# A change to a kernel

A Trainium2 kernel in Tile for eight cores. Each change is traced through the code before it is run; then its result is given, and at the end why.

## The inputs

From the reference program:

~~~python
kernel_name = 'mk_adaln_ffn_d1_seqx_r2_ff45a4'
~~~

The reference program's inputs, by name, type and shape, before any split over the cores:

~~~text
x: bfloat16 [32, 128, 2048]
cond_128: bfloat16 [32, 128]
fside_S_0: bfloat16 [128]
L0_cond_weight: bfloat16 [128, 32, 9]
L0_cond_c_weight: bfloat16 [128, 128]
L0_ffn_gate: bfloat16 [8, 16]
L0_ffn_kernel: bfloat16 [2048, 2048]
L0_ffn_bias: bfloat16 [2048]
L0_ffn_lora_A: bfloat16 [16, 32, 2048]
L0_ffn_lora_B: bfloat16 [16, 2048, 32]
L0_ffn_lora_A_shared: bfloat16 [32, 2048]
L0_ffn_lora_B_shared: bfloat16 [2048, 32]
~~~

## The kernel

This version passes the check below.

~~~python
from contextlib import ExitStack
from itertools import zip_longest
import ml_dtypes
import numpy as np
import concourse.bass as bass
import concourse.tile as tile
from concourse import mybir
from concourse.libnrt import PhysicalAddress, logical_to_physical_core_id
from concourse.masks import make_identity
from concourse.replica_groups import get_dma_mask_from_physical
BF16 = mybir.dt.bfloat16
F32 = mybir.dt.float32
ADD = mybir.AluOpType.add
MULT = mybir.AluOpType.mult
ENG = mybir.EngineType
GROUPS = [list(range(8))]
def input_shard_spec():
    every = ("core_a", "core_b", "hbm")
    return {
        "x": (every, None, None),
        "cond_128": (every, None),
        "L0_ffn_lora_A": (None, every, None),
        "L0_ffn_lora_B": (None, every, None),
    }
def _route(arm):
    rank = arm.logical % 8
    first = arm.logical - rank
    phys = [logical_to_physical_core_id(first + r, arm.node_id_4) for r in range(8)]
    pa = PhysicalAddress.from_phys(phys[0], node_id=arm.node_id_4)
    return rank, pa, [get_dma_mask_from_physical(p, phys[0]) for p in phys]
def kernel(tc, ins, outs):
    nc = tc.nc
    x = ins["x"]
    out = outs[0]
    NB, L, CB = 4, 2048, 4
    diag = np.zeros((128, 16), np.float32)
    for p in range(128):
        diag[p, p % 8] = 1.0
        diag[p, 8 + p // 64 * 4 + p % 4] = 1.0
    diag_d = nc.inline_tensor(diag, name="lora_diag")
    spread = np.zeros((16, 256), np.float32)
    for a in range(16):
        spread[a, 8 * a : 8 * a + 8] = 1.0
        for h in range(2):
            spread[a, 128 + 64 * h + 4 * a : 132 + 64 * h + 4 * a] = 1.0
    spread_d = nc.inline_tensor(spread.astype(ml_dtypes.bfloat16), name="lora_spread")
    with (
        ExitStack() as stack,
        tc.sbuf_pool(name="keep", bufs=1) as keep,
        tc.sbuf_pool(name="wpool", bufs=CB) as wpool,
        tc.tile_pool(name="dramp", bufs=1, space=bass.MemoryType.DRAM) as dramp,
    ):
        x_nat = keep.tile([128, NB, L], BF16, name="x_nat")
        hT = keep.tile([128, 16, NB * 128], BF16, name="hT")
        AT = keep.tile([128, 16, 2, 32], BF16, name="AT")
        BT = keep.tile([128, L], BF16, name="BT")
        AxT = keep.tile([128, 2, 128], BF16, name="AxT")
        biasB = keep.tile([128, L], BF16, name="biasB")
        kern = ins["L0_ffn_kernel"][:, :].rearrange("(B b i) m -> b B i m", B=4, b=128)
        wt = [None] * CB
        def load_w(cb, eng, dst):
            loads = [
                eng.dma_start(out=dst[:, B], in_=kern[:, B, :, cb * 512 : (cb + 1) * 512]) for B in range(4)
            ]
            return loads[0]
        def prefetch_w(cb, after):
            wt[cb] = wpool.tile([128, 4, 4, 512], BF16, name="wt")
            first = load_w(cb, nc.sync, wt[cb])
            tc.add_manual_dep(
                first.ins, after.ins.name,
                mybir.DependencyInfo(mybir.DependencyClass.Sync, mybir.DependencyReason.DATA),
                reason="other transfers go first",
            )
        pmain = stack.enter_context(tc.psum_pool(name="pmain", bufs=4))
        ps1 = stack.enter_context(tc.psum_pool(name="ps1", bufs=4))
        def new_acc():
            return pmain.tile([128, 512], F32, name="pm")
        def main_mm(ps, cb, n, k0, k1, lo=0, hi=512, start=False, stop=False):
            mms = [
                nc.tensor.matmul(
                    ps[:, lo:hi],
                    lhsT=hT[:, kt, n * 128 : (n + 1) * 128],
                    rhs=wt[cb][:, kt // 4, 3 - kt % 4, lo:hi],
                    start=start and kt == k0,
                    stop=stop and kt == k1 - 1,
                )
                for kt in range(k0, k1)
            ]
            return mms[0]
        def low_rank(cb, accs, start, stop):
            for ps, n, lo, hi in accs:
                rows = slice(64 * (n % 2), 64 * (n % 2) + 64)
                nc.tensor.matmul(
                    ps[:, lo:hi],
                    lhsT=AxT[rows, n // 2, :],
                    rhs=BT[rows, cb * 512 + lo : cb * 512 + hi],
                    start=start,
                    stop=stop,
                )
        def add_bias(cb, n):
            cols = slice(cb * 512, (cb + 1) * 512)
            nc.vector.tensor_tensor(out=x_nat[:, n, cols], in0=x_nat[:, n, cols], in1=biasB[:, cols], op=ADD)
        def add_x(ps, cb, n, lo=0, hi=512):
            xs = x_nat[:, n, cb * 512 + lo : cb * 512 + hi]
            nc.vector.tensor_tensor(out=xs, in0=ps[:, lo:hi], in1=xs, op=ADD)
        ready = [None] * (CB + 1)
        def prepare(cb):
            if cb == CB:
                return
            accs = []
            for i, (_, n, lo, hi) in enumerate([p for p in pieces if p[0] == cb]):
                ps = (
                    ps1.tile([128, 512], F32, name="ps") if i % 2 else pmain.tile([128, 512], F32, name="pm")
                )
                accs.append((ps, n, lo, hi))
            even = [a for a in accs if a[1] % 2 == 0]
            odd = [a for a in accs if a[1] % 2 == 1]
            order = [a for pair in zip_longest(odd, even) for a in pair if a is not None]
            low_rank(cb, order, True, False)
            ready[cb] = accs
        split = {(CB - 1, n): [0, 256, 512] for n in range(1, NB)}
        pieces = []
        for cb in range(CB):
            for n in range(NB):
                at = split.get((cb, n), [0, 512])
                pieces += [(cb, n, lo, hi) for lo, hi in zip(at, at[1:])]
        units = [(*p, 0, 128) for p in pieces[:-1]] + [(*pieces[-1], r, r + 32) for r in range(0, 128, 32)]
        ov = out[:, :, :].rearrange("(r n) o m -> n o r m", n=NB)
        def deliver(cc, sems, land0, land1, part, late):
            for arm in tc.SwitchCoreId([ENG.Pool, ENG.SP, ENG.Activation], n=256):
                rank, pa, masks = _route(arm)
                if rank == 0:
                    cc.wait_entry_barrier(synchronizes=[land0[:], land1[:]])
                    each = sum(m.bit_count() for m in masks[1:])
                for u, (cb, n, lo, hi, p0, p1) in enumerate(part):
                    land, t = (land0, n) if cb == 0 else (land1, (cb - 1) * NB + n)
                    sem = sems[u]
                    cols = slice(cb * 512 + lo, cb * 512 + hi)
                    if rank != 0:
                        cc.remote_dma(
                            land[p0:p1, t, rank - 1, lo:hi],
                            x_nat[p0:p1, n, cols],
                            remote_sem=sem,
                            pid=pa.pnc,
                            routing_id=pa.rid,
                            dma_engine_mask=masks[rank],
                        )
                        continue
                    left = len(part) - u
                    store = nc.gpsimd if left > late else (nc.scalar if left % 2 else nc.sync)
                    if p0 == 0:
                        nc.gpsimd.dma_start(out=ov[n][:, 0, cols], in_=x_nat[:, n, cols])
                    cc.wait_inc(sem, each, acquire=[land[p0:p1, t, :, lo:hi]])
                    store.dma_start(out=ov[n][p0:p1, 1:8, cols], in_=land[p0:p1, t, :, lo:hi])
        def compute(cb):
            for i, (ps, n, lo, hi) in enumerate(ready[cb]):
                if lo == 0:
                    add_bias(cb, n)
                half = 8 if i == len(ready[cb]) - 1 else 16
                main_mm(ps, cb, n, 0, half, lo, hi, stop=half == 16)
                if half < 16:
                    prepare(cb + 1)
                    main_mm(ps, cb, n, half, 16, lo, hi, stop=True)
                add_x(ps, cb, n, lo, hi)
        with (
            tc.sbuf_pool(name="p1", bufs=1) as p1,
            ExitStack() as open_here,
        ):
            open_here.enter_context(
                tc.manual_schedule(engines={ENG.PE, ENG.Activation, ENG.DVE, ENG.SP, ENG.Pool})
            )
            XS = 1056
            w_sb = p1.tile([128, 32, 9], BF16, name="w_sb")
            nc.sync.dma_start(out=w_sb[:], in_=ins["L0_cond_weight"][:, :, :])
            nc.scalar.dma_start(out=x_nat[:, 0, 0:XS], in_=x[0, :, 0:XS])
            nc.sync.dma_start(out=x_nat[:, 0, XS:], in_=x[0, :, XS:])
            cw_sb = p1.tile([128, 128], BF16, name="cw_sb")
            nc.sync.dma_start(out=cw_sb[:], in_=ins["L0_cond_c_weight"][:, :])
            cond = p1.tile([NB, 128], BF16, name="cond")
            nc.sync.dma_start(out=cond[:], in_=ins["cond_128"][:, :])
            biasr = p1.tile([128, 128], BF16, name="biasr")
            nc.vector.memset(biasr[:], 0.0)
            nc.sync.dma_start(out=biasr[0:1, :], in_=ins["fside_S_0"][:].rearrange("(u o) -> u o", u=1))
            dummy = p1.tile([128, 512], BF16, name="dummy")
            nc.vector.memset(dummy[:], 0.0)
            warm = p1.tile([1, 8], F32, name="warm")
            nc.vector.memset(warm[:], 0.0)
            nc.scalar.copy(out=warm[:], in_=warm[:])
            ident = keep.tile([128, 128], BF16, name="ident")
            make_identity(nc, ident[:])
            w4 = p1.tile([128, 12, 4, 32], BF16, name="w4")
            nc.vector.memset(w4[:], 0.0)
            ones = p1.tile([128, 128], BF16, name="ones")
            nc.vector.memset(ones[:], 1.0)
            X4 = p1.tile([128, NB, 4, 514], BF16, name="X4")
            nc.vector.memset(X4[:, :, :, 0:1], 0.0)
            nc.vector.memset(X4[:, :, :, 513:514], 0.0)
            nc.sync.dma_start(out=x_nat[:, 1, :], in_=x[1, :, :])
            wt[0] = wpool.tile([128, 4, 4, 512], BF16, name="wt")
            load_w(0, nc.sync, wt[0])
            rb = p1.tile([128, 1024], BF16, name="rb")
            nc.sync.dma_start(
                out=rb[:], in_=ins["L0_ffn_lora_B"][:, :, :].rearrange("a (v w) r -> (a v) (w r)", v=8)
            )
            ra = p1.tile([128, 1024], BF16, name="ra")
            la = ins["L0_ffn_lora_A"][:, :, :].rearrange("a r l -> (a r) l")
            for h in range(2):
                nc.sync.dma_start(out=ra[64 * h : 64 * h + 64, :], in_=la[:, 1024 * h : 1024 * h + 1024])
            nc.sync.dma_start(out=x_nat[:, 2, :], in_=x[2, :, :])
            sa = p1.tile([128, 512], BF16, name="sa")
            for B in range(4):
                nc.sync.dma_start(
                    out=sa[32 * B : 32 * B + 32, :], in_=ins["L0_ffn_lora_A_shared"][:, 512 * B : 512 * B + 512]
                )
            sb = p1.tile([128, 16, 32], BF16, name="sb")
            nc.sync.dma_start(
                out=sb[:], in_=ins["L0_ffn_lora_B_shared"][:, :].rearrange("(p c) r -> p c r", c=16)
            )
            nc.sync.dma_start(out=x_nat[:, 3, :], in_=x[3, :, :])
            nc.sync.dma_start(
                out=biasB[:],
                in_=ins["L0_ffn_bias"][:].rearrange("(u o) -> u o", u=1).broadcast_to([128, L]),
            )
            g16 = p1.tile([16, 8], BF16, name="g16")
            nc.gpsimd.dma_start(out=g16[:], in_=ins["L0_ffn_gate"][:, :].rearrange("b a -> a b"))
            spr = p1.tile([16, 256], BF16, name="spr")
            nc.gpsimd.dma_start(out=spr[:], in_=spread_d[:, :])
            dg = p1.tile([128, 16], F32, name="dg")
            nc.gpsimd.dma_start(out=dg[:], in_=diag_d[:, :])
            pd = ps1.tile([128, 512], F32, name="ps")
            for _ in range(5):
                nc.tensor.matmul(pd[:], lhsT=dummy[:, 0:128], rhs=dummy[:], start=True, stop=True)
            for j, put in enumerate(
                [nc.vector.tensor_copy, nc.vector.tensor_copy, nc.scalar.copy, nc.gpsimd.tensor_copy]
            ):
                put(out=w4[:, 3 - j : 12 - j, j, :], in_=w_sb[:].rearrange("p c k -> p k c"))
            T = p1.tile([128, 12, 128], BF16, name="T")
            for q in range(3):
                pst = ps1.tile([128, 4, 128], F32, name="ps")
                for s in range(4):
                    nc.tensor.matmul(pst[:, s, :], lhsT=w4[:, 4 * q + s, :, :], rhs=ident[:], start=True, stop=True)
                nc.scalar.copy(out=T[:, 4 * q : 4 * q + 4, :], in_=pst[:])
            pcw = ps1.tile([128, 128], F32, name="ps")
            nc.tensor.matmul(pcw[:], lhsT=cw_sb[:], rhs=ident[:], start=True, stop=True)
            cwT = p1.tile([128, 128], BF16, name="cwT")
            nc.scalar.copy(out=cwT[:], in_=pcw[:])
            pcd = ps1.tile([128, NB], F32, name="ps")
            nc.tensor.matmul(pcd[:], lhsT=cond[:], rhs=ident[0:NB, 0:NB], start=True, stop=True)
            condB = p1.tile([128, NB, 128], BF16, name="condB")
            nc.scalar.copy(
                out=condB[:], in_=pcd[:].rearrange("p (n u) -> p n u", u=1).broadcast_to([128, NB, 128])
            )
            def spread_x(n, who, lo=0, hi=L):
                for g in range(4):
                    for j in range(4):
                        e = who[4 * g + j]
                        dst = X4[32 * j : 32 * j + 32, n, g, 1 + lo // 4 : 1 + hi // 4]
                        src = x_nat[32 * g : 32 * g + 32, n, lo:hi].rearrange("p (b j) -> p j b", j=4)[:, j, :]
                        if e == "v":
                            nc.vector.tensor_copy(out=dst, in_=src)
                        elif e == "p":
                            nc.gpsimd.tensor_copy(out=dst, in_=src)
                        else:
                            nc.scalar.copy(out=dst, in_=src)
            def conv_mm(n, B):
                ps = ps1.tile([128, 4, 128], F32, name="ps")
                for g in range(4):
                    for d in range(3):
                        lo = 128 * B + d
                        last = nc.tensor.matmul(
                            ps[:, :, 32 * g : 32 * g + 32],
                            lhsT=X4[:, n, g, lo : lo + 128],
                            rhs=T[:, 4 * d : 4 * d + 4, 32 * g : 32 * g + 32],
                            start=d == 0,
                            stop=d == 2,
                        )
                return ps, last
            def conv_out(n, B, ps):
                nc.vector.tensor_tensor(
                    out=hT[:, 4 * B : 4 * B + 4, n * 128 : (n + 1) * 128],
                    in0=ps[:],
                    in1=cb_sb[:, n : n + 1, :].broadcast_to([128, 4, 128]),
                    op=ADD,
                )
            def conv(n):
                for B in range(4):
                    ps, last = conv_mm(n, B)
                    conv_out(n, B, ps)
                return last
            spread_x(0, "vvpvvpvpvvpvpvvp", 0, XS)
            c0 = [conv_mm(0, 0)[0]]
            pcb = ps1.tile([128, NB, 128], F32, name="ps")
            nc.tensor.matmul(
                pcb[:], lhsT=ones[:],
                rhs=biasr[:].rearrange("p (u o) -> p u o", u=1).broadcast_to([128, NB, 128]),
                start=True, stop=False,
            )
            for n in range(NB):
                nc.tensor.matmul(pcb[:, n, :], lhsT=condB[:, n, :], rhs=cwT[:], start=False, stop=n == NB - 1)
            cb_sb = p1.tile([128, NB, 128], F32, name="cb_sb")
            spread_x(0, "vpvavpvavpvavpva", XS, L)
            nc.scalar.copy(out=cb_sb[:], in_=pcb[:])
            c0.append(conv_mm(0, 1)[0])
            for B in range(2):
                conv_out(0, B, c0[B])
            for B in range(2, 4):
                conv_out(0, B, conv_mm(0, B)[0])
            acc = [None] * NB
            acc[0] = new_acc()
            main_mm(acc[0], 0, 0, 0, 8, start=True)
            pg = ps1.tile([128, 2, 8], F32, name="ps")
            for h in range(2):
                nc.tensor.matmul(
                    pg[:, h], lhsT=spr[:, 128 * h : 128 * h + 128], rhs=g16[:], start=True, stop=True
                )
            GBA = p1.tile([128, 2, 8, 8], BF16, name="GBA")
            main_mm(acc[0], 0, 0, 8, 12)
            spread_x(1, "papvapavpapvpapv")
            for h in range(2):
                nc.vector.tensor_tensor(
                    out=GBA[:, h],
                    in0=pg[:, h].rearrange("p (b u) -> p b u", u=1).broadcast_to([128, 8, 8]),
                    in1=dg[:, 8 * h : 8 * h + 8].rearrange("p (u v) -> p u v", u=1).broadcast_to([128, 8, 8]),
                    op=MULT,
                )
            conv(1)
            a2a_in = p1.tile([128, 8, 128], BF16, name="a2a_in")
            a2a_out = p1.tile([128, 8, 128], BF16, name="a2a_out")
            plb = ps1.tile([128, 8, 8, 8], F32, name="ps")
            for k in range(8):
                nc.tensor.matmul(
                    plb[:, k], lhsT=rb[:, 128 * k : 128 * k + 128], rhs=GBA[:, 0], start=True, stop=True
                )
            nc.scalar.copy(
                out=a2a_in[:, :, 64:128].rearrange("p b (v k) -> p k b v", k=8), in_=plb[:]
            )
            pla = ps1.tile([128, 8, 8, 8], F32, name="ps")
            rav = ra[:].rearrange("p (B b i) -> p B i b", B=2, i=4)
            for m in range(8):
                nc.tensor.matmul(
                    pla[:, m], lhsT=rav[:, m // 4, 3 - m % 4, :], rhs=GBA[:, 1], start=True, stop=True
                )
            nc.scalar.copy(
                out=a2a_in[:, :, 0:64].rearrange("p b (m q) -> p m b q", q=8), in_=pla[:]
            )
            with tc.collective(replica_groups=GROUPS, shared_outs=[a2a_out[:]], sems=1) as cc:
                inc = cc.remote_dma_broadcast_einops(
                    a2a_out[:], a2a_in[:], remote_sem=cc.sems[0], rearrange="R P S F -> S P R F"
                )
                cc.wait_inc(cc.sems[0], inc, acquire=[a2a_out[:]])
            main_mm(acc[0], 0, 0, 12, 16)
            psa = ps1.tile([128, 4, 128], F32, name="ps")
            sav = sa[:].rearrange("p (b i) -> p i b", i=4)
            for i in range(4):
                nc.tensor.matmul(psa[:, i], lhsT=sav[:, 3 - i, :], rhs=ident[:], start=True, stop=True)
            nc.scalar.copy(
                out=AT[:, :, 1, :].rearrange("p (B i) r -> p i B r", i=4),
                in_=psa[:].rearrange("p i (B r) -> p i B r", B=4),
            )
            psB = ps1.tile([128, 4, 128], F32, name="ps")
            for q in range(4):
                nc.tensor.matmul(psB[:, q], lhsT=sb[:, 4 * q : 4 * q + 4, :], rhs=ident[:], start=True, stop=True)
            BTs = BT[32:64, :].rearrange("r (p q c) -> r c q p", q=4, c=4)
            for c in range(4):
                nc.scalar.copy(out=BTs[:, c], in_=psB[32 * c : 32 * c + 32])
            nc.sync.dma_start(out=BT[96:128, :], in_=BT[32:64, :])
            spread_x(2, "vvpavpvapvpavpva")
            acc[1] = new_acc()
            first_mm = main_mm(acc[1], 0, 1, 0, 16, start=True)
            for cb in (1, 2):
                prefetch_w(cb, first_mm)
            spread_x(3, "vpavpavpavpavpav")
            for h in range(2):
                nc.vector.tensor_copy(
                    out=AT[:, 8 * h : 8 * h + 8, 0, :].rearrange("p m (s r) -> p s m r", s=8),
                    in_=a2a_out[:, :, 0:64].rearrange("p s (m h r) -> p h s m r", h=2, r=4)[:, h],
                )
            for r0 in (0, 64):
                BTo = BT[r0 : r0 + 32, :].rearrange("r (s f w) -> r w s f", s=8, w=4)
                for w in range(4):
                    nc.vector.tensor_copy(out=BTo[:, w], in_=a2a_out[32 * w : 32 * w + 32, :, 64:128])
            Ax = keep.tile([128, NB, 64], BF16, name="Ax")
            def ax_mm(n0):
                pax = ps1.tile([128, 2, 64], F32, name="ps")
                for n in range(2):
                    for kt in range(16):
                        nc.tensor.matmul(
                            pax[:, n, :], lhsT=hT[:, kt, (n0 + n) * 128 : (n0 + n + 1) * 128], rhs=AT[:, kt],
                            start=kt == 0, stop=kt == 15,
                        )
                nc.vector.tensor_copy(out=Ax[:, n0 : n0 + 2], in_=pax[:])
            def ax_t(n0):
                paT = ps1.tile([128, 128], F32, name="ps")
                for n in range(2):
                    nc.tensor.matmul(
                        paT[64 * n : 64 * n + 64, :], lhsT=Ax[:, n0 + n, :], rhs=ident[:], start=True, stop=True
                    )
                nc.scalar.copy(out=AxT[:, n0 // 2, :], in_=paT[:])
            ax_mm(0)
            for n in range(2):
                add_bias(0, n)
            for B in range(4):
                ps, _ = conv_mm(2, B)
                conv_out(2, B, ps)
                if B == 1:
                    ax_t(0)
            for B in range(4):
                ps, _ = conv_mm(3, B)
                conv_out(3, B, ps)
                if B == 0:
                    low_rank(0, [(acc[n], n, 0, 512) for n in range(2)], False, True)
                    for n in range(2):
                        add_x(acc[n], 0, n)
        with tc.sbuf_pool(name="landp", bufs=1) as landp:
            land0 = dramp.tile([128, NB, 7, 512], BF16, name="land0")
            land1 = landp.tile([128, (CB - 1) * NB, 7, 512], BF16, name="land1")
            with tc.collective(replica_groups=GROUPS, shared_outs=[land0[:], land1[:]], sems=len(units)) as cc:
                with tc.manual_schedule(engines={ENG.PE, ENG.DVE, ENG.SP, ENG.Pool, ENG.Activation}):
                    ax_mm(2)
                    acc[2] = new_acc()
                    first_mm = main_mm(acc[2], 0, 2, 0, 4, start=True)
                    prefetch_w(3, first_mm)
                    ax_t(2)
                    for n in range(2, NB):
                        add_bias(0, n)
                    main_mm(acc[2], 0, 2, 4, 8)
                    acc[3] = new_acc()
                    low_rank(0, [(acc[3], 3, 0, 512)], True, False)
                    low_rank(0, [(acc[2], 2, 0, 512)], False, False)
                    prepare(1)
                    main_mm(acc[2], 0, 2, 8, 16, stop=True)
                    add_x(acc[2], 0, 2)
                    main_mm(acc[3], 0, 3, 0, 16, stop=True)
                    add_x(acc[3], 0, 3)
                    for cb in range(1, CB):
                        compute(cb)
                    deliver(cc, cc.sems, land0, land1, units, 7)
~~~

## The check

Each version is built for the chip and then run in the instruction-level simulator with its race detector on. The run must end, and the outputs must be finite and agree with the reference within bounds. A version can fail by a data race, a semaphore race, a deadlock, NaN or inf, wrong values, a read of memory that it has not written, or a refusal by the build. The simulator fills memory that was never written with NaN and refuses most reads of bytes that still belong to an earlier tile. Tile gives a tile its slot at its first write; tiles of one tag take their slots in the order in which the code first writes them, while other ready work may be reordered; a deadlock over slots is found when the kernel is built.

## Change 1, to the kernel above

~~~diff
--- before.py
+++ after.py
@@ -118,47 +118,65 @@
             order = [a for pair in zip_longest(odd, even) for a in pair if a is not None]
             low_rank(cb, order, True, False)
             ready[cb] = accs
-        split = {(CB - 1, n): [0, 256, 512] for n in range(1, NB)}
         pieces = []
         for cb in range(CB):
-            for n in range(NB):
-                at = split.get((cb, n), [0, 512])
-                pieces += [(cb, n, lo, hi) for lo, hi in zip(at, at[1:])]
-        units = [(*p, 0, 128) for p in pieces[:-1]] + [(*pieces[-1], r, r + 32) for r in range(0, 128, 32)]
+            at = [0, 512] if cb < CB - 1 else [0, 256, 512]
+            pieces += [(cb, n, lo, hi) for n in range(NB) for lo, hi in zip(at, at[1:])]
+        group = {0: 4, 1: 2, 2: 1, 3: 1}
+        units = []
+        for p in pieces[:-1]:
+            if not units or units[-1][0][0] != p[0] or len(units[-1]) == group[p[0]]:
+                units.append([])
+            units[-1].append((*p, 0, 128))
+        units += [[(*pieces[-1], r, r + 32)] for r in range(0, 128, 32)]
         ov = out[:, :, :].rearrange("(r n) o m -> n o r m", n=NB)
-        def deliver(cc, sems, land0, land1, part, late):
+        def deliver(cc, sems, land0, land1, late):
+            def landing(cb, n):
+                return (land0, n) if cb == 0 else (land1, (cb - 1) * NB + n)
             for arm in tc.SwitchCoreId([ENG.Pool, ENG.SP, ENG.Activation], n=256):
                 rank, pa, masks = _route(arm)
                 if rank == 0:
                     cc.wait_entry_barrier(synchronizes=[land0[:], land1[:]])
                     each = sum(m.bit_count() for m in masks[1:])
-                for u, (cb, n, lo, hi, p0, p1) in enumerate(part):
-                    land, t = (land0, n) if cb == 0 else (land1, (cb - 1) * NB + n)
-                    sem = sems[u]
-                    cols = slice(cb * 512 + lo, cb * 512 + hi)
+                for u, unit in enumerate(units):
                     if rank != 0:
-                        cc.remote_dma(
-                            land[p0:p1, t, rank - 1, lo:hi],
-                            x_nat[p0:p1, n, cols],
-                            remote_sem=sem,
-                            pid=pa.pnc,
-                            routing_id=pa.rid,
-                            dma_engine_mask=masks[rank],
-                        )
+                        for cb, n, lo, hi, p0, p1 in unit:
+                            land, t = landing(cb, n)
+                            cc.remote_dma(
+                                land[p0:p1, t, rank - 1, lo:hi],
+                                x_nat[p0:p1, n, cb * 512 + lo : cb * 512 + hi],
+                                remote_sem=sems[u],
+                                pid=pa.pnc,
+                                routing_id=pa.rid,
+                                dma_engine_mask=masks[rank],
+                            )
                         continue
-                    left = len(part) - u
+                    left = len(units) - u
                     store = nc.gpsimd if left > late else (nc.scalar if left % 2 else nc.sync)
-                    if p0 == 0:
-                        nc.gpsimd.dma_start(out=ov[n][:, 0, cols], in_=x_nat[:, n, cols])
-                    cc.wait_inc(sem, each, acquire=[land[p0:p1, t, :, lo:hi]])
-                    store.dma_start(out=ov[n][p0:p1, 1:8, cols], in_=land[p0:p1, t, :, lo:hi])
+                    for cb, n, lo, hi, p0, p1 in unit:
+                        cols = slice(cb * 512 + lo, cb * 512 + hi)
+                        if p0 == 0:
+                            nc.gpsimd.dma_start(out=ov[n][:, 0, cols], in_=x_nat[:, n, cols])
+                    got = []
+                    for cb, n, lo, hi, p0, p1 in unit:
+                        land, t = landing(cb, n)
+                        got.append(land[p0:p1, t, :, lo:hi])
+                    cc.wait_inc(sems[u], each * len(unit), acquire=got)
+                    for (cb, n, lo, hi, p0, p1), src in zip(unit, got):
+                        store.dma_start(out=ov[n][p0:p1, 1:8, cb * 512 + lo : cb * 512 + hi], in_=src)
         def compute(cb):
             for i, (ps, n, lo, hi) in enumerate(ready[cb]):
                 if lo == 0:
                     add_bias(cb, n)
-                half = 8 if i == len(ready[cb]) - 1 else 16
+                last = i == len(ready[cb]) - 1
+                if last and cb == CB - 1:
+                    for at in range(lo, hi, 128):
+                        main_mm(ps, cb, n, 0, 16, at, at + 128, stop=True)
+                        add_x(ps, cb, n, at, at + 128)
+                    return
+                half = 8 if last else 16
                 main_mm(ps, cb, n, 0, half, lo, hi, stop=half == 16)
-                if half < 16:
+                if last:
                     prepare(cb + 1)
                     main_mm(ps, cb, n, half, 16, lo, hi, stop=True)
                 add_x(ps, cb, n, lo, hi)
@@ -434,4 +452,4 @@
                     add_x(acc[3], 0, 3)
                     for cb in range(1, CB):
                         compute(cb)
-                    deliver(cc, cc.sems, land0, land1, units, 7)
+                    deliver(cc, cc.sems, land0, land1, 8)
~~~

### Trace

1. The diff, hunk by hunk.
   - `split` is removed. `pieces` now cuts every `n` of `cb == 3` into `[0, 256, 512]`; before, `n == 0` was whole. This touches the tiles that `prepare(3)` takes from tags `pm` and `ps`.
   - `units` becomes a list of lists, grouped by `group = {0: 4, 1: 2, 2: 1, 3: 1}`. This touches the semaphore count `sems=len(units)`.
   - `deliver` loops over units, with one semaphore per unit and `each * len(unit)` as the wait value. It touches `land0`, `land1`, `x_nat` and `out`.
   - `compute` runs the last piece of `cb == 3` in 128-column steps and replaces `if half < 16` by `if last`. It touches one PSUM bank and `x_nat`.
   - The call's `late` goes from 7 to 8, which changes the store queues.

2. Units. `pieces` has 4 + 4 + 4 + 8 = 20 entries, and the last is `(3, 3, 256, 512)`. Over `pieces[:-1]`, `cb` 0 gives one unit of 4, `cb` 1 two units of 2, `cb` 2 four units of 1, and `cb` 3 seven units of 1. The four row quarters of the last piece follow. The total is 1 + 2 + 4 + 7 + 4 = 18, against 22 before. `sems=len(units)` follows the new length and `u` runs 0 to 17, so no index leaves the list.

3. Semaphores. Can a wait of one unit be met by another unit's increments? Sender and receiver both use `sems[u]` with the same `u`. Unit 0 has four `cc.remote_dma` calls per sender, and the receiver waits for `each * 4`, where `each` sums the mask bits of ranks 1 to 7. Nothing waits for a partial value on that semaphore, so the full count means that all four pieces from all seven senders have posted. Units 1 and 2 wait for `each * 2`, and the rest for `each`. The counts agree.

4. Landing addresses and stores. `landing(0, n)` gives `(land0, n)`. `landing(3, 3)` gives index 2*4 + 3 = 11 of 12. The `got` views cover `p0:p1` and `lo:hi` as the senders write them, and `acquire=got` names every one before the stores read it. With `late` 8, `left` 18 to 9 uses `nc.gpsimd`, and 8 to 1 alternates `nc.sync` and `nc.scalar`. These are plain DMAs, legal on each of those queues. The local store under `if p0 == 0` runs once per piece, the last piece included (at `r == 0`), so every column of plane 0 is written once.

5. The 128-column finish. For `cb == 3`, the last piece has `lo, hi = 256, 512`, so `at` is 256, then 384. `low_rank(cb, order, True, False)` has already written columns 256 to 512 of that tile with `start`. Each `main_mm(ps, cb, n, 0, 16, at, at + 128, stop=True)` has `start=False`, so on a chip it adds to those columns; the Trainium skill's PSUM page says that without `first_mm` a matmul adds where the bit is set.
   Does the Vector read of columns 256 to 384 collide with the matmuls of 384 to 512 in the same bank? Tile's same-bank tracking serializes two engines within one tensor, so the second sweep waits for the read. `add_bias` is skipped here because `lo` is 256, but the piece with `lo == 0` of `n == 3` has already added it over all 512 columns. The early `return` skips only `prepare(4)`, which returned at once. On a chip the values are right.

6. The condition `if last`. For `cb` 1 and 2, `last` and `half < 16` are the same. For `cb` 3 the last piece returns earlier, so that branch is unaffected.

7. PSUM slots for `prepare`. Line: `ps1.tile([128, 512], F32, name="ps") if i % 2 else pmain.tile([128, 512], F32, name="pm")`. Both pools have `bufs=4`, and each fp32 tile of 512 columns is a 2 KiB bank, so the eight banks are all assigned.
   `prepare(1)`: four pieces, two `pm` and two `ps`. `acc[2]` and `acc[3]` hold two `pm` slots, so 2 + 2 fits. `prepare(2)` runs at the half of piece 3 of `cb` 1: piece 3 has odd `i` and holds one `ps`. Two more `ps` make three, which fits.
   `prepare(3)` is called in `compute(2)` at `i == 3`. There are now eight pieces: `i` = 0, 2, 4, 6 take four `pm`, and `i` = 1, 3, 5, 7 take four `ps`. The old text had seven pieces, so three `ps`.

8. What is still live at that call? In `compute(2)`, pieces 0, 1 and 2 have finished `main_mm` and have their `add_x` ahead, so both `pm` slots and the `ps` slot of piece 1 can be freed. Piece 3 sits in `ps`. Its `main_mm(ps, cb, n, 0, 8, ...)` has been issued; its second half and its `add_x` come after `prepare(cb + 1)`. So one `ps` slot is live and three are free, while four are wanted.

9. The write order inside `prepare(3)`. `odd` holds `n` 1 low (`pm`), 1 high (`ps`), 3 low (`pm`), 3 high (`ps`); `even` holds 0 low, 0 high, 2 low, 2 high likewise. `zip_longest(odd, even)` gives: 1 low, 0 low, 1 high, 0 high, 3 low, 2 low, 3 high, 2 high. The four `pm` writes get slots after the earlier `add_x` instructions. The `ps` writes for 1 high, 0 high and 3 high take the three free slots. The eighth matmul, for 2 high, is the first write of a fourth `ps` tile and has to wait for a release.

10. Who can release it? The three new `ps` tiles are read only in `compute(3)`, later. The remaining holder is piece 3 of `cb` 2, whose last reader is `add_x(ps, cb, n, lo, hi)`. That reads the sum after `main_mm(ps, cb, n, half, 16, lo, hi, stop=True)`, which stands after `prepare(cb + 1)` on the tensor engine.
    Could those matmuls go ahead of the blocked one? The block is under `tc.manual_schedule(engines={ENG.PE, ENG.DVE, ...})`, which by its name and engine list keeps the tensor engine in written order. The Trainium skill's TensorE page says matmuls start and end in program order and only weight loads are pulled ahead. So the blocked matmul stands before the eight matmuls whose result must be read to unblock it: a cycle. The other pool cannot help, since `pm` and `ps` are separate tags and pools.

11. Forecast. Grouping, counts and addresses close. The extra cut of `(3, 0)` raises the `ps` demand in `prepare(3)` from three to four while piece 3 of `cb` 2 holds the fourth slot. The cycle does not depend on timing and is met when slots are assigned at build, before any simulated value. The remaining doubt is whether manual scheduling lets the later matmuls pass. A deadlock over PSUM slots is expected.

Verdict before the run: it deadlocks (chance of passing: 4 in 100).

### Result

The version deadlocked.

~~~text
concourse.bass_interp.DeadlockException: Deadlock detected!
Tile ps_921 (needed by I-931, InstMatmult from kernel.py::93) is waiting for a slot of tag 'ps' (without tag= or offset=, a tile's tag is its name) of pool 'ps1' (bufs=4); all of that tag's slots are held by ps_839, ps_917, ps_919, ps_923.
If the tiles on a line above must be live at the same time, raise bufs= for their tag or give some of them another tag.
Core 0, ins I-932, InstMatmult from kernel.py::80 deadlocked waiting for instruction I-931, InstMatmult from kernel.py::93 to start in instruction I-932
Core 0, ins I-933, InstMatmult from kernel.py::80 deadlocked waiting for instruction I-932, InstMatmult from kernel.py::80 to start in instruction I-933
Core 0, ins I-934, InstMatmult from kernel.py::80 deadlocked waiting for instruction I-933, InstMatmult from kernel.py::80 to start in instruction I-934
Core 0, ins I-940, InstTensorTensor from kernel.py::105 deadlocked waiting for instruction I-939, InstMatmult from kernel.py::80 to complete in instruction I-940
Core 0, ins I-941, InstTensorTensor from kernel.py::102 deadlocked waiting for instruction I-940, InstTensorTensor from kernels/tile_own_
~~~

## Why change 1 failed

Another version passed the same check. Against the failing version:

~~~diff
--- before.py
+++ after.py
@@ -120,13 +120,19 @@
             ready[cb] = accs
         pieces = []
         for cb in range(CB):
-            at = [0, 512] if cb < CB - 1 else [0, 256, 512]
-            pieces += [(cb, n, lo, hi) for n in range(NB) for lo, hi in zip(at, at[1:])]
+            for n in range(NB):
+                at = [0, 256, 512] if cb == CB - 1 and n > 0 else [0, 512]
+                pieces += [(cb, n, lo, hi) for lo, hi in zip(at, at[1:])]
         group = {0: 4, 1: 2, 2: 1, 3: 1}
         units = []
         for p in pieces[:-1]:
             if not units or units[-1][0][0] != p[0] or len(units[-1]) == group[p[0]]:
                 units.append([])
+            cb, n, lo, hi = p
+            if cb == CB - 1 and hi - lo == 512:
+                units[-1].append((cb, n, 0, 256, 0, 128))
+                units.append([(cb, n, 256, 512, 0, 128)])
+                continue
             units[-1].append((*p, 0, 128))
         units += [[(*pieces[-1], r, r + 32)] for r in range(0, 128, 32)]
         ov = out[:, :, :].rearrange("(r n) o m -> n o r m", n=NB)
@@ -169,11 +175,6 @@
                 if lo == 0:
                     add_bias(cb, n)
                 last = i == len(ready[cb]) - 1
-                if last and cb == CB - 1:
-                    for at in range(lo, hi, 128):
-                        main_mm(ps, cb, n, 0, 16, at, at + 128, stop=True)
-                        add_x(ps, cb, n, at, at + 128)
-                    return
                 half = 8 if last else 16
                 main_mm(ps, cb, n, 0, half, lo, hi, stop=half == 16)
                 if last:
~~~

`compute(2)` reaches its last piece, `i == 3`, in a `ps` tile (likely ps_839, by its number). It issues `main_mm(ps, cb, n, 0, half, lo, hi, stop=half == 16)` with `half == 8`, then `prepare(cb + 1)`. The changed `at` cuts `(3, 0)` too, so `cb == 3` has eight pieces. Four of them, `i` = 1, 3, 5, 7, take `ps` tiles, while `ps1` has `bufs=4` and one slot is still held.

The first matmuls for 1 high, 0 high and 3 high fill the other three slots. 2 high, likely ps_921, waits at I-931. The held tile is freed only after `add_x`, which follows eight more matmuls, I-932 to I-939. I-932 waits for I-931 to start, and I-940 waits for I-939 to complete: a cycle.

The deciding rule, from the message, is that a tile's first write waits for a free slot of its tag; it also shows the tensor engine's order kept.

In the passing kernel `split` covered only `n` 1 to 3: seven pieces, three `ps` tiles, plus one held, makes four. The repair's `n > 0` restores that, a real cure. It still sends `(3, 0)` as two halves, cutting the transfer but not the PSUM tile. Removing the 128-column finish does not touch the cause.

On a chip. The build stops while the instructions are being ordered, so no program exists and nothing reaches a chip.

The trace in hindsight. Steps 7 to 10 decided it: the fourth `ps` tile, 2 high as the last first-write, and the eight matmuls behind it all match the message.

This side claim is false. Step 5: "The early `return` skips only `prepare(4)`". It also skips the shared `main_mm` calls and the final `add_x`, whose work the 128-column sweeps replace.

Step 10 took the kept order from the name of `tc.manual_schedule`; the message settles that doubt, since I-932 waits for I-931 to start. The values of the 128-column finish in step 5 are not run, as the passing version removes it. The grouped waits of steps 2 to 4 stand in the version that passed, which also has 18 units: 1 + 2 + 4 + 7 + 4, with `(3, 0)` counted as two.

To carry over. When a change cuts work into more pieces whose tiles alternate between two PSUM pools, recount the tiles of each tag at the point where the next block is prepared, including the one whose sum is still unfinished. Check whether its release stands behind the new first writes on the tensor engine.
